# A change to a kernel

A Trainium2 kernel in raw Bass. Each change is traced through the code before it is run; then its result is given, and at the end why.

## The inputs

From the reference program:

~~~python
kernel_name = 'mk_adaln_attn_ffn_d1_seqx_r8_93ae92'
~~~

The reference program's inputs, by name, type and shape:

~~~text
x: float32 [128, 32, 128]
itok_B_0_2: int32 [128]
itok_B_0_63: int32 [128]
L0_cond_W1: float32 [128, 32]
L0_cond_b1: float32 [32]
L0_cond_v: float32 [32]
L0_attn_W_kv_down: float32 [128, 128]
L0_attn_W_k_up: float32 [128, 128]
L0_attn_W_v_up: float32 [128, 128]
L0_attn_W_q: float32 [128, 128]
L0_attn_W_q_rope: float32 [128, 32]
L0_attn_W_k_rope: float32 [128, 32]
L0_attn_W_o: float32 [128, 128]
L0_cond2_W: float32 [64, 128, 128]
L0_cond2_b: float32 [64, 128]
L0_ffn_gate_w: float32 [64, 128]
L0_ffn_gate_bias: float32 [64]
L0_ffn_We_gate: float32 [64, 128, 64]
L0_ffn_We_up: float32 [64, 128, 64]
L0_ffn_We_down: float32 [64, 64, 128]
L0_ffn_Ws_gate: float32 [128, 64]
L0_ffn_Ws_up: float32 [128, 64]
L0_ffn_Ws_down: float32 [64, 128]
~~~

## The kernel

This version passes the check below. Parts that the changes do not touch are left out, as marked.

~~~python
import numpy as np
import concourse.bass as bass
from concourse import mybir
from concourse.alu_op_type import AluOpType as ALU
from contextlib import ExitStack
F32 = mybir.dt.float32
F32R = mybir.dt.float32r
I32 = mybir.dt.int32
ACT = mybir.ActivationFunctionType
AX = mybir.AxisListType.X
P = 128
D = 128
SEQ = 32
NSEQ = 128
HEADS, HD = 16, 8
ROPE = 32
TOK = 512
NBLK = NSEQ * SEQ // TOK
TILES = TOK // P
SPT = P // SEQ
SPB = TOK // SEQ
CATS = 64
E, F = 64, 64
GROUPS, PER_GROUP, TOP_GROUPS, TOP_K = 8, 8, 4, 8
ROUTE_SCALE = 2.5
NPAIR = E // 2
UNITS = NPAIR + 1
ATT_SCALE = 1.0 / float(np.sqrt(HD + ROPE))
MASKED = -1.0e30
HG = 4
NG = HEADS // HG
VC = HD + 1
W_COLS, W_TOTAL = {}, 0
for _n, _w in (("kvT", D), ("q", D), ("k", D), ("v", D), ("kr", 2 * ROPE), ("o", D), ("qr", 2 * ROPE),
               ("w1", 32), ("b1", 1), ("vcol", 1), ("gate", E)):
    W_COLS[_n] = (W_TOTAL, _w)
    W_TOTAL += _w
C_COLS, C_TOTAL = {}, 0
for _n, _w in (("ident", P), ("head_of_group", HG), ("group", NG), ("causal", SEQ), ("neg0", SEQ), ("neg1", SEQ),
               ("neg2", SEQ), ("count", 3), ("rotary", SEQ), ("lower", GROUPS * GROUPS), ("index", 1)):
    C_COLS[_n] = (C_TOTAL, _w)
    C_TOTAL += _w
def shape_constants():
    c = np.zeros((P, C_TOTAL), np.float32)
    def col(name):
        a, w = C_COLS[name]
        return c[:, a:a + w]
    p = np.arange(P)
    j = (p % SEQ)[:, None]
    l = np.arange(SEQ)[None, :]
    col("ident")[:] = np.eye(P)
    col("head_of_group")[:] = (p % 32 // HD)[:, None] == np.arange(HG)
    col("group")[:] = (p // 32)[:, None] == np.arange(NG)
    col("causal")[:] = np.where(l <= j, 0.0, MASKED)
    for name, seen in (("neg0", l <= j), ("neg1", l >= j), ("neg2", l != j)):
        col(name)[:] = np.where(seen, 0.0, MASKED)
        col("count")[:, int(name[-1])] = seen.sum(1)
    inv = (1.0 / np.float32(10000.0) ** (np.arange(0, ROPE, 2, dtype=np.float32) / ROPE)).astype(np.float32)
    angle = np.outer(inv, np.arange(SEQ, dtype=np.float32)).astype(np.float32)
    half = p % ROPE % (ROPE // 2)
    sign = np.where(p % ROPE < ROPE // 2, -1.0, 1.0)[:, None]
    col("rotary")[:] = np.where((p < 2 * ROPE)[:, None], np.cos(angle)[half], np.sin(angle)[half] * sign)
    g = np.arange(GROUPS)
    col("lower")[:] = (g[None, :] < g[:, None]).reshape(1, -1)
    col("index")[:, 0] = p
    return c
def adaln_attention_moe(nc, x_tok, x_feat, prompt, cats, cond_w, cond_b, weights, consts, gate_bias,
                        we_gate, we_up, we_down, ws_gu, ws_down, out):
    ctx = ExitStack()
    with ctx:
        def sb(name, shape, dt=F32):
            return ctx.enter_context(nc.sbuf_tensor(name, shape, dt))
        def sem(name):
            return ctx.enter_context(nc.semaphore(name))
        w = sb("w", [P, W_TOTAL])
        c = sb("c", [P, C_TOTAL])
        W = {n: w[:, a:a + k] for n, (a, k) in W_COLS.items()}
        C = {n: c[:, a:a + k] for n, (a, k) in C_COLS.items()}
        wg_hi, wg_lo = sb("wg_hi", [P, UNITS, P], F32R), sb("wg_lo", [P, UNITS, P], F32R)
        wu_hi, wu_lo = sb("wu_hi", [P, NPAIR, P], F32R), sb("wu_lo", [P, NPAIR, P], F32R)
        wd_hi, wd_lo = sb("wd_hi", [P, UNITS, D], F32R), sb("wd_lo", [P, UNITS, D], F32R)
        k_w, v_w = sb("k_w", [P, D]), sb("v_w", [P, D])
        rope_w = sb("rope_w", [P, P])
        vrep = sb("vrep", [P, TILES, SEQ])
        gbias = sb("gbias", [P, E])
        cat_row = sb("cat_row", [CATS, NSEQ], I32)
        cat_bias = sb("cat_bias", [P, NSEQ])
        xf = sb("xf", [P, TOK])
        s_t = sb("s_t", [P, TILES, HEADS * SEQ])
        small = sb("small", [P, 16])
        h_feat = sb("h_feat", [P, TOK])
        q_grp = sb("q_grp", [P, NG, TOK])
        k_blk = sb("k_blk", [P, HG, TOK])
        wcat = k_blk[:, :, :].rearrange("p a b -> p (a b)").rearrange("p (s h) -> p s h", h=D)
        v_blk = sb("v_blk", [P, TILES, SPT, NG, HG * VC])
        pt_sb = sb("pt_sb", [P, 2, NG * P])
        rot = pt_sb[0:2 * ROPE]
        rope_sum = sb("rope_sum", [2 * ROPE, TOK])
        k_rope = sb("k_rope", [ROPE, TOK])
        rope_mask = sb("rope_mask", [P, TILES, SEQ])
        head_max = sb("head_max", [P, TILES, HEADS])
        rden = sb("rden", [P, TILES, HEADS])
        att = sb("att", [P, TILES, HEADS, HD])
        att_feat = h_feat
        x2_next = sb("x2_next", [P, TOK])
        c2_tok = att[:, :, :, :].rearrange("p t h d -> p (t h d)")
        c2 = sb("c2", [P, TOK])
        score = sb("score", [P, TILES, E])
        biased = sb("biased", [P, TILES, E])
        rt = sb("rt", [P, 3, TILES * E])
        best = sb("best", [P, TILES, 8])
# ... lines 112 to 115 left out
        NCW = 4
        NH = 3
# ... lines 118 to 122 left out
        stage = cwb
        xf_in = [k_blk[:, i, :] for i in range(4)] + [xf[:, :], x2_next[:, :], c2_tok, h_feat[:, :]]
        xt_in = [q_grp[:, i, :] for i in range(4)] + [act_w[:, 2, :], hid[:, 2, :], y[:, :],
                                                      rt[:, 0:2, :].rearrange("p a n -> p (a n)")]
        hidden = s_t[:, 0:2, :].rearrange("p a n -> p (a n)").rearrange("p (i n) -> p i n", n=P)
        pooled = s_t[:, 2:4, :]
        pool_pt = pt_sb[:, :, :].rearrange("p i (t s j) -> p i t s j", t=TILES, s=SPT)
        tiles32 = "p a (n l) -> p (a n) l"
        neg = act_w[:, 0:2, :].rearrange(tiles32, l=SEQ)
        pool_p = hid[:, 0:2, :].rearrange(tiles32, l=SEQ)
        mask_tmp = hid[:, 0:2, :].rearrange(tiles32, l=SEQ)
        stats = x2[:, 0:8 * NSEQ // SPT].rearrange("p (k n) -> p k n", k=8)
        pt_i = best[:, :, :].rearrange("p a n -> p (a n)")[:, 0:NSEQ // SPT].bitcast(I32)
        cat_table = c2[0:CATS, 0:D]
        onehot = c2[0:CATS, D:D + NSEQ]
        h_dram = nc.dram_tensor("pooled_scratch", [P, (NBLK + 1) * TOK], F32).ap()
        cw_dram = nc.dram_tensor("cw_scratch", [E, NSEQ * SEQ], F32).ap()
        def bank(name):
            return ctx.enter_context(nc.psum_tensor(name, [P, 512], F32))
        A0, A1, A2 = bank("A0"), bank("A1"), bank("A2")
        G = [bank("G0"), bank("G1")]
        U = [bank("U0"), bank("U1")]
        Y = bank("Y")
        S = {}
        for name in """consts_in xf_in0 xf_in1 xt_ps xt_ready stage_in0 stage_in1 stage_in2 stage_in3
                small_in split_hi split_lo setup fold_ps folded cat_ps cat_read hidden_ps tanh_done score_ps pool_sub pool_exp
                pool_prob pooled_ps pooled_ready h_stored0 h_stored1
                h_in res_in krope_in krope_ready wcat_in cw_stored y_free cwb_in0 cwb_in1 cwb_in2 cwb_in3
                q_ps rope_ps k_ps q_ready rot_ready rope_summed k_ready v_ps v_ready rope_score_ps rope_mask_ready
                score_tile_ps biased_tile sub_tile prob_tile probT_ps probT_ready av_ps att_ready attT_ps attT_ready
                wo_ps x2_ready c2tok_ps c2tok_ready c2_ps c2_ready gate_ps tanh_gate score_ready biased_ready cw_ready cwT_ps cwT_ready
                dve_chain c_hi_ready c_lo_ready x2_moved gate_done silu_done up_done weighted hid_ready hi_ready
                lo_ready shared_lo_ready down_done y_ready sum_free""".split():
            S[name] = sem(name)
        stage_in = [S[f"stage_in{i}"] for i in range(4)]
        cwb_in = [S[f"cwb_in{i}"] for i in range(4)]
        EXPS = 10
        LENT = EXPS + 1
        def gate_bank(p):
            return A0 if p == LENT else G[p % 2]
        def up_bank(p):
            return A2 if p == LENT else U[p % 2]
        def wait(eng, name, value):
            if not (isinstance(value, int) and value <= 0):
                eng.wait_ge(S[name], value)
        HALF = NBLK // 2
        CONSTS = 6 * 16
        NSPLIT = 24
        EARLY = 6
        SPLITS = {}
        for _i, _p in enumerate([4, 4, 5, 6, 7, 8, 9, 9, 11, 12, 14, 16, 20, 21, 21, 22, 22, 23, 23]):
            SPLITS.setdefault(_p, []).append(EARLY + _i)
        LATER = 16
        assert EARLY + _i == NSPLIT
        CHAIN_SETUP = 13
        CHAIN_POOL = 10
        CHAIN_BASE = CHAIN_SETUP + CHAIN_POOL
        CHAIN = 25
        CWT = 31
        WARM_LOADS, WARM_SOFTMAX, WARM_POOLED = 5, 16, 4
        WARM = {0: 10, 5: 4, 9: 12, 12: 3, 13: 3, 14: 3, 15: 3, 16: 3, 17: 3, 18: 4, 19: 3, 20: 3, 21: 34}
        block = ctx.enter_context(nc.Block())
        @block.sync
        def _(sp):
            for dst, src in ((c[:, :], consts), (w[:, :], weights), (pt_i, prompt),
                             (cat_row[:, :], cats.to_broadcast([CATS, NSEQ])), (cat_table, cond_b),
                             (gbias[:, :], gate_bias.to_broadcast([P, E]))):
                sp.dma_start(dst, src).then_inc(S["consts_in"], 16)
            def stage_load(i):
                if i >= 4:
                    sp.wait_ge(S["split_lo"], i - 3)
                if i < NSPLIT:
                    src = (we_gate, we_up, we_down)[i // 8][:, bass.ts(i % 8, TOK)]
                    sp.dma_start(stage[:, i % 4, :], src).then_inc(stage_in[i % 4], 16)
                else:
                    sp.dma_start(stage[:, 0, 0:2 * F], ws_gu).then_inc(stage_in[0], 16)
                    sp.dma_start(stage[0:F, 0, 2 * F:2 * F + D], ws_down).then_inc(S["small_in"], 16)
            kinds = []
            def attention_loads(p, blk):
                if p == 0:
                    wait(sp, "x2_ready", blk)
                    sp.dma_start(xf[:, :], x_feat[:, bass.ds(blk * TOK, TOK)]).then_inc(S["res_in"], 16)
                elif p == 4:
                    sp.wait_ge(S["rope_summed"], blk + 1)
                    sp.dma_start(k_rope[:, :], rope_sum[ROPE:2 * ROPE, :]).then_inc(S["krope_in"], 16)
                elif 9 <= p < 13:
                    if p == 9:
                        kinds.clear()
                    for s in range(4 * (p - 9), 4 * (p - 9) + 4):
                        kinds.append(sp.value_load(cat_row[0:1, bass.ds(blk * SPB + s, 1)], min_val=0, max_val=CATS - 1))
                elif 13 <= p < 17:
                    if p == 13:
                        sp.wait_ge(S["score_tile_ps"], blk * TILES + TILES)
                    for s in range(4 * (p - 13), 4 * (p - 13) + 4):
                        sp.dma_start(wcat[:, s, :], cond_w[bass.ds(kinds[s] * D, D), :]).then_inc(S["wcat_in"], 16)
                elif p == 21:
                    sp.wait_ge(S["wo_ps"], blk + 1)
                    sp.dma_start(h_feat[:, :], h_dram[:, bass.ds(blk * TOK + TOK, TOK)]).then_inc(S["h_in"], 16)
                elif p == 32:
                    sp.wait_ge(S["cwT_ready"], blk + 1)
                    dst = cw_dram[:, bass.ds(blk * TOK, TOK)].rearrange("e (u two n) -> e u two n", two=2, n=P)
                    for i in range(2):
                        sp.dma_start(dst[:, :, i, :], cw_feat[E * i:E * i + E, :].rearrange("e (u n) -> e u n", n=P))\
                            .then_inc(S["cw_stored"], 16)
            for j in range(2):
                for i in range(HALF * j, HALF * j + HALF):
                    sp.dma_start(xf_in[i], x_feat[:, bass.ts(i, TOK)]).then_inc(S[f"xf_in{j}"], 16)
            for i in range(4):
                stage_load(i)
            for i in range(1, NBLK):
                sp.wait_ge(S["pooled_ready"], i + 1)
                sp.dma_start(h_dram[:, bass.ts(i, TOK)], pooled[:, i % 2, :]).then_inc(S[f"h_stored{i % 2}"], 16)
                if i >= 2:
                    stage_load(i + 2)
            sp.dma_start(h_dram[:, bass.ts(NBLK, TOK)], pooled[:, 1, :]).then_inc(S["h_stored0"], 16)
            attention_loads(0, 0)
            for p in range(9, 13):
                attention_loads(p, 0)
            for i in range(NBLK + 2, 18):
                stage_load(i)
            for p in range(13, 17):
                attention_loads(p, 0)
            for i in range(2):
                sp.wait_ge(S[f"h_stored{i}"], 16 * HALF)
            attention_loads(21, 0)
            for i in range(18, NSPLIT + 1):
                stage_load(i)
            attention_loads(32, 0)
            def experts_loads(b, following):
                for p in range(UNITS):
                    if following is not None:
                        attention_loads(p, following)
                    if p < NPAIR:
                        sp.wait_ge(S["weighted"], (b + 1) * NPAIR + max(0, p - NCW + 1))
                        if p == 0:
                            sp.wait_ge(S["split_lo"], NSPLIT + 1)
                            sp.wait_ge(S["cw_stored"], (b + 1) * 32)
                        src = cw_dram[2 * p:2 * p + 2, bass.ds(b * TOK, TOK)].unsqueeze(0).to_broadcast([F, 2, TOK])
                        sp.dma_start(cwb[:, p % NCW, :], src).then_inc(cwb_in[p % NCW], 16)
            with sp.Fori(0, NBLK - 1) as b:
                experts_loads(b, b + 1)
            experts_loads(NBLK - 1, None)
            sp.wait_ge(S["h_in"], 16 * NBLK)
            sp.wait_ge(S["y_free"], 16 * NBLK + 16)
        @block.scalar
        def _(act):
            def attention_step(p, blk):
                if 1 <= p < 5:
                    if p == 1:
                        act.wait_ge(S["q_ps"], blk + 1)
                    nc.scalar.mul(q_grp[:, p - 1, :], A2[:, :], C["group"][:, p - 1:p]).then_inc(S["q_ready"], 1)
                elif 5 <= p < 9:
                    s = p - 5
                    if s == 0:
                        act.wait_ge(S["v_ps"], blk + 1)
                    for r in range(HG):
                        src = A0[32 * s:32 * s + 32, :].rearrange("p (t c r d) -> p t c r d", t=TILES, c=NG, r=HG)
                        dst = v_blk[32 * r:32 * r + 32, :, s, :, r * VC:r * VC + HD]
                        last = nc.scalar.copy(dst, src[:, :, :, r, :])
                    last.then_inc(S["v_ready"], 1)
                elif p == EXPS:
                    for t in range(TILES):
                        act.wait_ge(S["sub_tile"], blk * TILES + t + 1)
                        nc.scalar.activation(s_t[:, t, :], s_t[:, t, :], ACT.Exp, scale=ATT_SCALE)\
                            .then_inc(S["prob_tile"], 1)
                        if t == 2 and not isinstance(blk, int):
                            rounded(blk - 1, p)
                elif 12 <= p < 16:
                    t = p - 12
                    act.wait_ge(S["probT_ps"], blk * TILES + t + 1)
                    if t >= 2:
                        act.wait_ge(S["av_ps"], blk * TILES + t - 1)
                    nc.scalar.copy(pt_sb[:, t % 2, :], A1[:, :]).then_inc(S["probT_ready"], 1)
                elif p == 17:
                    act.wait_ge(S["attT_ps"], blk + 1)
                    nc.scalar.copy(att_feat[:, :], A1[:, :]).then_inc(S["attT_ready"], 1)
                elif p == 19:
                    act.wait_ge(S["c2tok_ps"], blk + 1)
                    nc.scalar.copy(c2_tok, A1[:, :]).then_inc(S["c2tok_ready"], 1)
                elif p == 21:
                    act.wait_ge(S["gate_ps"], blk + 1)
                    nc.scalar.activation(score[:, :, :].rearrange("p t e -> p (t e)"), A2[:, 0:TILES * E], ACT.Tanh,
                                         scale=0.5).then_inc(S["tanh_gate"], 1)
                    act.wait_ge(S["tanh_gate"], blk + 1)
                    nc.scalar.activation(score[:, :, :].rearrange("p t e -> p (t e)"),
                                         score[:, :, :].rearrange("p t e -> p (t e)"), ACT.Copy, bias=0.5,
                                         scale=0.5).then_inc(S["score_ready"], 1)
                elif p == CWT:
                    act.wait_ge(S["cwT_ps"], blk + 1)
                    wait(act, "cw_stored", blk * 32)
                    nc.scalar.copy(cw_feat[:, :], A0[:, 0:TOK // 2]).then_inc(S["cwT_ready"], 1)
            def switch(blk):
                wait(act, "gate_done", blk * UNITS)
                act.wait_ge(S["c2_ready"], blk + 1)
                nc.scalar.copy(c_hi[:, :], c2[:, :]).then_inc(S["c_hi_ready"], 1)
            def split(i):
                act.wait_ge(stage_in[i % 4], 16 * (i // 4 + 1))
                if i < NSPLIT:
                    hi = (wg_hi, wu_hi, wd_hi)[i // 8]
                    nc.scalar.copy(hi[:, 4 * (i % 8):4 * (i % 8) + 4, :].rearrange("p a b -> p (a b)"),
                                   stage[:, i % 4, :]).then_inc(S["split_hi"], 1)
                else:
                    act.wait_ge(S["small_in"], 16)
                    nc.scalar.copy(wg_hi[:, NPAIR, :], stage[:, 0, 0:2 * F])
                    nc.scalar.copy(wd_hi[0:F, NPAIR, :], stage[0:F, 0, 2 * F:2 * F + D]).then_inc(S["split_hi"], 1)
            act.sem_inc(S["y_free"], 16)
            act.wait_ge(S["consts_in"], CONSTS)
            act.wait_ge(S["fold_ps"], 1)
            nc.scalar.copy(k_w[:, :], A2[:, 0:D])
            nc.scalar.copy(v_w[:, :], A2[:, D:2 * D])
            for i in range(2):
                nc.scalar.copy(rope_w[:, 2 * ROPE * i:2 * ROPE * i + ROPE], W["qr"][:, bass.ts(i, ROPE)])
                last = nc.scalar.copy(rope_w[:, 2 * ROPE * i + ROPE:2 * ROPE * (i + 1)],
                                      A2[:, 2 * D + ROPE * i:2 * D + ROPE * (i + 1)])
            last.then_inc(S["folded"], 1)
            def pool_hidden(j):
                act.wait_ge(S["hidden_ps"], j + 1)
                nc.scalar.activation(hidden[:, HALF * j:HALF * j + HALF, :].rearrange("p i n -> p (i n)"), G[j][:, :],
                                     ACT.Tanh, bias=W["b1"]).then_inc(S["tanh_done"], 1)
            def turned(i):
                act.wait_ge(S["xt_ps"], i + 1)
                nc.scalar.copy(xt_in[i], (A0, A1)[i % 2][:, :]).then_inc(S["xt_ready"], 1)
            def pool_exp(j):
                act.wait_ge(S["pool_sub"], j + 1)
                part = pool_p[:, HALF * TILES * j:HALF * TILES * (j + 1), :]
                nc.scalar.activation(part, part, ACT.Exp).then_inc(S["pool_exp"], 1)
            pool_hidden(0)
            for i in range(HALF):
# ... lines 351 to 357 left out
            pool_exp(1)
            act.wait_ge(S["cat_ps"], 1)
            nc.scalar.copy(cat_bias[:, :], Y[:, 0:NSEQ]).then_inc(S["cat_read"], 1)
            for i in range(NBLK):
                act.wait_ge(S["pooled_ps"], i + 1)
                if i == 0:
                    nc.scalar.copy(h_feat[:, :], A0[:, :]).then_inc(S["pooled_ready"], 1)
                    split(0)
                    continue
                if i >= 3:
                    act.wait_ge(S[f"h_stored{i % 2}"], 16 * ((i - 1) // 2))
                nc.scalar.copy(pooled[:, i % 2, :], (A0, A1)[i % 2][:, :]).then_inc(S["pooled_ready"], 1)
                if i < EARLY:
                    split(i)
# ... lines 372 to 377 left out
            def silu(b, p):
                act.wait_ge(S["gate_done"], b * UNITS + p + 1)
                if p < NPAIR:
                    nc.scalar.activation(gate_bank(p)[:, :], gate_bank(p)[:, :], ACT.Silu).then_inc(S["silu_done"], 1)
                else:
                    act.wait_ge(S["hid_ready"], b * UNITS + p - NH + 1)
                    nc.scalar.activation(act_w[0:F, p % NH, :], gate_bank(p)[0:F, :], ACT.Silu)\
                        .then_inc(S["silu_done"], 1)
            def rounded(b, p):
                act.wait_ge(S["hid_ready"], b * UNITS + p + 1)
                n = P if p < NPAIR else F
                nc.scalar.copy(hid_hi[0:n, p % NH, :], hid[0:n, p % NH, :]).then_inc(S["hi_ready"], 1)
            def experts(b, following):
                for p in range(1, UNITS):
# ... lines 392 to 404 left out
                    if p == 4:
                        nc.scalar.copy(x2[:, :], x2_next[:, :]).then_inc(S["x2_moved"], 1)
                rounded(b, UNITS - 1)
                if following is not None:
# ... lines 409 to 417 left out
        def _(pool):
            def rope_add(blk):
                pool.wait_ge(S["rot_ready"], blk + 1)
                nc.gpsimd.tensor_add(rope_sum[:, :], rot[:, 0, :], rot[:, 1, :]).then_inc(S["rope_summed"], 1)
            def attention_step(p, blk):
                if 6 <= p < 10:
                    t = p - 6
                    pool.wait_ge(S["biased_tile"], blk * TILES + t + 1)
                    s = s_t[:, t, :].rearrange("p (h k) -> p h k", k=SEQ)
                    nc.gpsimd.tensor_sub(s, s, head_max[:, t, :].unsqueeze(2).to_broadcast([P, HEADS, SEQ]))\
                        .then_inc(S["sub_tile"], 1)
                elif p == 20:
                    pool.wait_ge(S["score_ready"], blk + 1)
                    nc.gpsimd.tensor_add(biased[:, :, :], score[:, :, :],
                                         gbias[:, :].unsqueeze(1).to_broadcast([P, TILES, E])).then_inc(S["biased_ready"], 1)
            def split(i):
                pool.wait_ge(S["split_hi"], i + 1)
                if i < NSPLIT:
                    hi, lo = ((wg_hi, wg_lo), (wu_hi, wu_lo), (wd_hi, wd_lo))[i // 8]
                    hi, lo = (a[:, 4 * (i % 8):4 * (i % 8) + 4, :].rearrange("p a b -> p (a b)") for a in (hi, lo))
                    nc.gpsimd.tensor_sub(lo, stage[:, i % 4, :], hi.bitcast(F32)).then_inc(S["split_lo"], 1)
                else:
                    nc.gpsimd.tensor_sub(wg_lo[:, NPAIR, :], stage[:, 0, 0:2 * F], wg_hi[:, NPAIR, :].bitcast(F32))
                    nc.gpsimd.tensor_sub(wd_lo[0:F, NPAIR, :], stage[0:F, 0, 2 * F:2 * F + D],
                                         wd_hi[0:F, NPAIR, :].bitcast(F32)).then_inc(S["split_lo"], 1)
            pool.memset(pool_pt[:, :, :, :, :], 0.0)
            nc.gpsimd.memset(v_blk[:, :, :, :, :], 0.0).then_inc(S["setup"], 1)
            pool.wait_ge(S["setup"], 1)
            v_ones = v_blk[:, :, :, :, :].rearrange("p t s c m -> p (t s c) m")
            for r in range(HG):
                last = nc.gpsimd.memset(v_ones[32 * r:32 * r + 32, :, r * VC + HD:r * VC + VC], 1.0)
            last.then_inc(S["setup"], 1)
            pool.wait_ge(S["setup"], 2)
            for i in range(EARLY):
                split(i)
            rope_add(0)
            for p in range(UNITS):
                attention_step(p, 0)
                for i in SPLITS.get(p, ()):
                    split(i)
            rope_add(1)
            def experts(b, following):
                for p in range(UNITS):
                    if p < NPAIR:
                        pool.wait_ge(S["hi_ready"], b * UNITS + p + 1)
                        nc.gpsimd.tensor_sub(hid_lo[:, p % NH, :], hid[:, p % NH, :],
                                             hid_hi[:, p % NH, :].bitcast(F32)).then_inc(S["lo_ready"], 1)
                    if following is not None:
                        attention_step(p, following)
                if following is not None:
                    rope_add(following + 1)
            with pool.Fori(0, NBLK - 1) as b:
                experts(b, b + 1)
            experts(NBLK - 1, None)
        @block.vector
        def _(dve):
            steps = [0]
            def chain(ins, blk):
                steps[0] += 1
                ins.then_inc(S["dve_chain"], 1)
                dve.wait_ge(S["dve_chain"], CHAIN_BASE + blk * CHAIN + steps[0])
            def rotate(blk):
                dve.wait_ge(S["rope_ps"], blk + 1)
                for i in range(2):
                    rows = slice(2 * ROPE * i, 2 * ROPE * (i + 1))
                    last = nc.vector.tensor_mul(
                        rot[:, i, :].rearrange("p (s t) -> p s t", t=SEQ),
                        A0[rows, :].rearrange("p (s t) -> p s t", t=SEQ),
                        C["rotary"][rows].unsqueeze(1).to_broadcast([2 * ROPE, SPB, SEQ]))
                last.then_inc(S["rot_ready"], 1)
            def after_chain(blk):
                dve.wait_ge(S["dve_chain"], CHAIN_BASE + blk * CHAIN + steps[0])
            def attention_step(p, blk):
                if p == 0:
                    steps[0] = 0
                elif 1 <= p < 5:
                    if p == 2 and isinstance(blk, int):
                        dve.wait_ge(S["rope_summed"], 1)
                        nc.vector.tensor_copy(k_rope[:, :], rope_sum[ROPE:2 * ROPE, :]).then_inc(S["krope_ready"], 1)
                    h = p - 1
                    if h == 0:
                        dve.wait_ge(S["k_ps"], blk + 1)
                    nc.vector.tensor_scalar(k_blk[:, h, :], A1[:, :], C["head_of_group"][:, h:h + 1], None, ALU.mult)\
                        .then_inc(S["k_ready"], 1)
                elif p == 5:
                    dve.wait_ge(S["rope_score_ps"], blk + 1)
                    nc.vector.tensor_add(rope_mask[:, :, :], A2[:, 0:TILES * SEQ].rearrange("p (t k) -> p t k", k=SEQ),
                                         C["causal"].unsqueeze(1).to_broadcast([P, TILES, SEQ]))\
                        .then_inc(S["rope_mask_ready"], 1)
                elif 6 <= p < 10:
                    t = p - 6
                    if t == 0:
                        dve.wait_ge(S["rope_mask_ready"], blk + 1)
                    dve.wait_ge(S["score_tile_ps"], blk * TILES + t + 1)
                    s = s_t[:, t, :].rearrange("p (h k) -> p h k", k=SEQ)
                    chain(nc.vector.tensor_add(s, (A2, A1)[t % 2][:, :].rearrange("p (h k) -> p h k", k=SEQ),
                                               rope_mask[:, t, :].unsqueeze(1).to_broadcast([P, HEADS, SEQ])), blk)
                    nc.vector.tensor_reduce(head_max[:, t, :], s, AX, ALU.max).then_inc(S["biased_tile"], 1)
                elif 13 <= p < 17:
                    t = p - 13
                    ps = (A0, A2)[t % 2][:, 0:HEADS * VC].rearrange("p (h m) -> p h m", m=VC)
                    dve.wait_ge(S["av_ps"], blk * TILES + t + 1)
                    chain(nc.vector.reciprocal(rden[:, t, :], ps[:, :, HD]), blk)
                    nc.vector.tensor_mul(att[:, t, :, :], ps[:, :, 0:HD],
                                         rden[:, t, :].unsqueeze(2).to_broadcast([P, HEADS, HD]))\
                        .then_inc(S["att_ready"], 1)
                elif p == 18:
                    wait(dve, "x2_moved", blk)
                    dve.wait_ge(S["res_in"], 16 * blk + 16)
                    dve.wait_ge(S["wo_ps"], blk + 1)
                    nc.vector.tensor_add(x2_next[:, :], A0[:, :], xf[:, :]).then_inc(S["x2_ready"], 1)
                elif p == 20:
                    dve.wait_ge(S["c2_ps"], blk + 1)
                    nc.vector.tensor_add(c2[:, :].rearrange("p (s t) -> p s t", t=SEQ),
                                         A0[:, :].rearrange("p (s t) -> p s t", t=SEQ),
                                         cat_bias[:, bass.ds(blk * SPB, SPB)].unsqueeze(2).to_broadcast([P, SPB, SEQ]))\
                        .then_inc(S["c2_ready"], 1)
                elif 22 <= p < 30:
                    routing(2 * (p - 22), blk)
            def attention_half_step(p, blk):
                if 23 <= p < 31:
                    routing(2 * (p - 23) + 1, blk)
            flat = biased[:, :, :].rearrange("p t (g e) -> p (t g) e", e=PER_GROUP)
            TG = TILES * GROUPS
            rest = rt[:, 0, :].rearrange("p (t e) -> p t e", e=E)
            TAKEN, NO_SCORE = -3.0e38, 3.0e38
            def sorted_pair(level, which):
                width, at = PER_GROUP >> (level + 1), TG * (PER_GROUP - (PER_GROUP >> level))
                return rt[:, which, at:at + TG * width].rearrange("p (n w) -> p n w", w=width)
            def merge(level):
                width = PER_GROUP >> (level + 1)
                v, low = sorted_pair(level - 1, 0), sorted_pair(level - 1, 1)
                nc.vector.tensor_tensor(sorted_pair(level, 0), v[:, :, 0:width], v[:, :, width:2 * width], ALU.max)
                nc.vector.tensor_tensor(sorted_pair(level, 1), v[:, :, 0:width], v[:, :, width:2 * width], ALU.min)
                return nc.vector.tensor_tensor(others(level), low[:, :, 0:width], low[:, :, width:2 * width], ALU.max)
            def others(level):
                width = PER_GROUP >> (level + 1)
                return rt[:, 2, 0:TG * width].rearrange("p (n w) -> p n w", w=width)
            def routing(step, blk):
                if step not in (0, 6, 8, 11, 12):
                    after_chain(blk)
                group_score, group_left = rt[:, 2, 64:64 + TG], rt[:, 2, 128:128 + TG]
                if step == 0:
                    dve.wait_ge(S["biased_ready"], blk + 1)
                    a, b = flat[:, :, 0:PER_GROUP // 2], flat[:, :, PER_GROUP // 2:PER_GROUP]
                    nc.vector.tensor_tensor(sorted_pair(0, 0), a, b, ALU.max)
                    last = nc.vector.tensor_tensor(sorted_pair(0, 1), a, b, ALU.min)
                elif step in (1, 3):
                    last = merge((step + 1) // 2)
                elif step in (2, 4):
                    low = sorted_pair(step // 2, 1)
                    last = nc.vector.tensor_tensor(low, low, others(step // 2), ALU.max)
                elif step == 5:
                    last = nc.vector.tensor_add(group_score, sorted_pair(2, 0)[:, :, 0], sorted_pair(2, 1)[:, :, 0])
                elif step == 6:
                    for t in range(TILES):
                        last = nc.vector.max(best[:, t, :], group_score[:, bass.ts(t, GROUPS)])
                elif step == 7:
                    last = nc.vector.memset(best[:, :, TOP_GROUPS:], NO_SCORE)
                elif step == 8:
                    for t in range(TILES):
                        part = bass.ts(t, GROUPS)
                        last = nc.vector.match_replace(group_left[:, part], best[:, t, :], group_score[:, part], TAKEN)
                elif step == 9:
                    last = nc.vector.tensor_scalar(group_left, group_left, TAKEN, MASKED, ALU.not_equal, ALU.mult)
                elif step == 10:
                    last = nc.vector.tensor_add(flat, flat, group_left.unsqueeze(2).to_broadcast([P, TG, PER_GROUP]))
                elif step == 11:
                    for t in range(TILES):
                        last = nc.vector.max(best[:, t, :], biased[:, t, :])
                elif step == 12:
                    for t in range(TILES):
                        last = nc.vector.match_replace(rest[:, t, :], best[:, t, :], biased[:, t, :], TAKEN)
                elif step == 13:
                    last = nc.vector.scalar_tensor_tensor(rt[:, 0, :], rt[:, 0, :], TAKEN,
                                                          score[:, :, :].rearrange("p t e -> p (t e)"),
                                                          ALU.is_equal, ALU.mult)
                elif step == 14:
                    last = nc.vector.tensor_reduce(small[:, 0:TILES], rest, AX, ALU.add)
                elif step == 15:
                    chain(nc.vector.tensor_scalar(small[:, 0:TILES], small[:, 0:TILES], 1e-20, 1.0 / ROUTE_SCALE,
                                                  ALU.add, ALU.mult), blk)
                    chain(nc.vector.reciprocal(small[:, 4:4 + TILES], small[:, 0:TILES]), blk)
                    nc.vector.tensor_mul(cw[:, :, :], rest, small[:, 4:4 + TILES].unsqueeze(2)
                                         .to_broadcast([P, TILES, E])).then_inc(S["cw_ready"], 1)
                    assert steps[0] == CHAIN, steps[0]
                    return
                steps[0] += 1
                last.then_inc(S["dve_chain"], 1)
                if step + 1 in (6, 8, 11, 12):
                    after_chain(blk)
            def setup(ins):
                steps[0] += 1
                ins.then_inc(S["dve_chain"], 1)
                dve.wait_ge(S["dve_chain"], steps[0])
# ... lines 613 to 638 left out
            def half(a, j):
                return a[:, HALF * TILES * j:HALF * TILES * (j + 1)]
            def over_row(a):
                return a.unsqueeze(2).to_broadcast([P, HALF * TILES, SEQ])
            for j in range(2):
                part = half(pool_p, j)
                dve.wait_ge(S["score_ps"], j + 1)
                setup(nc.vector.tensor_add(part, U[j][:, :].rearrange("p (n l) -> p n l", l=SEQ), half(neg, j)))
                setup(nc.vector.tensor_reduce(half(largest, j), part, AX, ALU.max))
                nc.vector.tensor_sub(part, part, over_row(half(largest, j))).then_inc(S["pool_sub"], 1)
            dve.wait_ge(S["setup"], 2)
            for j in range(2):
                part = half(pool_p, j)
                dve.wait_ge(S["pool_exp"], j + 1)
                setup(nc.vector.tensor_reduce(half(total, j), part, AX, ALU.add))
                setup(nc.vector.tensor_mul(half(total, j), half(total, j), half(count[0], j)))
# ... lines 655 to 674 left out
            def switch(blk):
                dve.wait_ge(S["c_hi_ready"], blk + 1)
                nc.vector.tensor_sub(c_lo[:, :], c2[:, :], c_hi[:, :].bitcast(F32)).then_inc(S["c_lo_ready"], 1)
            switch(0)
            rotate(1)
            def experts(b, following):
                for p in range(UNITS):
# ... lines 682 to 691 left out
                    else:
                        dve.wait_ge(S["down_done"], b * UNITS + p - NH + 1)
                    n, up = (P, up_bank(p)[:, :]) if p < NPAIR else (F, gate_bank(p)[F:2 * F, :])
                    nc.vector.tensor_mul(hid[0:n, p % NH, :], act_w[0:n, p % NH, :], up).then_inc(S["hid_ready"], 1)
                    if following is not None:
# ... lines 697 to 707 left out
                dve.wait_ge(S["y_ready"], b + 1)
                dve.sem_inc(S["sum_free"], 1)
            with dve.Fori(0, NBLK - 1) as b:
                experts(b, b + 1)
            experts(NBLK - 1, None)
        @block.tensor
        def _(pe):
            def mm(dst, lhsT, rhs, **k):
                k.setdefault("start", True)
                k.setdefault("stop", True)
                return nc.tensor.matmul(dst, lhsT, rhs, **k)
            def first_products(blk):
                if isinstance(blk, int) and blk == 0:
                    pe.wait_ge(S["pooled_ready"], NBLK)
                else:
                    pe.wait_ge(S["h_in"], blk * 16)
                wait(pe, "cwT_ready", blk)
                mm(A0[:, :], rope_w[:, :], h_feat[:, :]).then_inc(S["rope_ps"], 1)
                mm(A1[:, :], k_w[:, :], h_feat[:, :]).then_inc(S["k_ps"], 1)
                mm(A2[:, :], W["q"], h_feat[:, :]).then_inc(S["q_ps"], 1)
            def attention_step(p, blk):
                if p == UNITS - 1:
                    first_products(blk + 1)
                elif p == 2:
                    pe.wait_ge(S["rot_ready"], blk + 1)
                    for t in range(TILES - 1):
                        mm(A0[:, bass.ts(t, P)], h_feat[:, bass.ts(t, P)], v_w[:, :])
                elif p == 5:
                    pe.wait_ge(S["q_ready"], blk * NG + NG)
                    if isinstance(blk, int):
                        pe.wait_ge(S["krope_ready"], 1)
                    else:
                        pe.wait_ge(S["krope_in"], blk * 16)
                    t = TILES - 1
                    last = mm(A0[:, bass.ts(t, P)], h_feat[:, bass.ts(t, P)], v_w[:, :])
                    last.then_inc(S["v_ps"], 1)
                    for s in range(SPB):
                        t, r = divmod(s, SPT)
                        last = mm(A2[32 * r:32 * r + 32, bass.ts(t, SEQ)], rope_sum[0:ROPE, bass.ts(s, SEQ)],
                                  k_rope[:, bass.ts(s, SEQ)])
                    last.then_inc(S["rope_score_ps"], 1)
                elif 6 <= p < 10:
                    t = p - 6
                    if t == 0:
                        pe.wait_ge(S["rope_mask_ready"], blk + 1)
                        pe.wait_ge(S["k_ready"], blk * HG + HG)
                    elif t >= 2:
                        pe.wait_ge(S["biased_tile"], blk * TILES + t - 1)
                    for g in range(NG):
                        for r in range(SPT):
                            tok = bass.ts(t * SPT + r, SEQ)
                            last = mm((A2, A1)[t % 2][32 * r:32 * r + 32, bass.ts(g, P)], q_grp[:, g, tok], k_blk[:, :, tok])
                    last.then_inc(S["score_tile_ps"], 1)
                if 12 <= p < 16:
                    t = p - 12
                    pe.wait_ge(S["prob_tile"], blk * TILES + t + 1)
                    if t == 0:
                        pe.wait_ge(S["biased_tile"], blk * TILES + TILES)
                    else:
                        pe.wait_ge(S["probT_ready"], blk * TILES + t)
                    for g in range(NG):
                        last = nc.tensor.transpose(A1[:, bass.ts(g, P)], s_t[:, t, bass.ts(g, P)], C["ident"])
                    last.then_inc(S["probT_ps"], 1)
                if 13 <= p < 17:
                    t = p - 13
                    pe.wait_ge(S["probT_ready"], blk * TILES + t + 1)
                    if t == 0:
                        if isinstance(blk, int):
                            pe.wait_ge(S["v_ready"], TILES)
                        else:
                            pe.wait_ge(S["weighted"], blk * NPAIR + LENT + 1)
                    elif t == 1 and not isinstance(blk, int):
                        pe.wait_ge(S["hid_ready"], (blk - 1) * UNITS + LENT + 1)
                    elif t >= 2:
                        pe.wait_ge(S["att_ready"], blk * TILES + t - 1)
                    for g in range(NG):
                        for r in range(SPT):
                            last = mm((A0, A2)[t % 2][32 * r:32 * r + 32, bass.ts(g, HG * VC)],
                                      pt_sb[:, t % 2, g * P + 32 * r:g * P + 32 * r + 32], v_blk[:, t, r, g, :])
                    last.then_inc(S["av_ps"], 1)
                elif p == 17:
                    pe.wait_ge(S["att_ready"], blk * TILES + TILES)
                    for t in range(TILES):
                        last = nc.tensor.transpose(A1[:, bass.ts(t, P)], att[:, t, :, :].rearrange("p h d -> p (h d)"),
                                                   C["ident"])
                    last.then_inc(S["attT_ps"], 1)
                elif p == 18:
                    pe.wait_ge(S["attT_ready"], blk + 1)
                    mm(A0[:, :], W["o"], att_feat[:, :]).then_inc(S["wo_ps"], 1)
                elif p == 19:
                    pe.wait_ge(S["x2_ready"], blk + 1)
# ... lines 799 to 806 left out
                        last = nc.tensor.transpose(A0[:, bass.ts(t, P)], c2_tok[:, bass.ts(t, D)], C["ident"])
# ... lines 808 to 820 left out
            first, width = W_COLS["k"][0], 2 * D + 2 * ROPE
            mm(A2[:, 0:width], W["kvT"], w[:, first:first + width]).then_inc(S["fold_ps"], 1)
            def warm(n):
                for _ in range(n):
                    mm(Y[:, 0:P], C["ident"], C["ident"])
            def pool_hidden(j):
                pe.wait_ge(S[f"xf_in{j}"], 16 * HALF)
                for i in range(HALF):
                    for t in range(TILES):
                        last = mm(G[j][32 * t:32 * t + 32, bass.ts(i, P)], W["w1"], xf_in[HALF * j + i][:, bass.ts(t, P)])
                last.then_inc(S["hidden_ps"], 1)
            def pool_scores(j):
                pe.wait_ge(S["tanh_done"], j + 1)
                dst = U[j][:, :].rearrange("p (i t l) -> p i t l", t=TILES, l=SEQ)
                for t in range(TILES):
                    for s in range(SPT):
                        last = mm(dst[32 * s:32 * s + 32, :, t, :], vrep[:, t, :],
                                  hidden[:, HALF * j:HALF * j + HALF, bass.ts(s, SEQ)])
                last.then_inc(S["score_ps"], 1)
            def turn(i):
                if i >= 2:
                    pe.wait_ge(S["xt_ready"], i - 1)
                for t in range(TILES):
                    last = nc.tensor.transpose((A0, A1)[i % 2][:, bass.ts(t, P)], xf_in[i][:, bass.ts(t, P)], C["ident"])
                last.then_inc(S["xt_ps"], 1)
# ... lines 846 to 857 left out
            warm(WARM_SOFTMAX)
            mm(Y[:, 0:NSEQ], cat_table, onehot).then_inc(S["cat_ps"], 1)
            pe.wait_ge(S["xt_ready"], NBLK)
            for i in range(NBLK):
# ... lines 862 to 867 left out
                last.then_inc(S["pooled_ps"], 1)
            pe.wait_ge(S["folded"], 1)
            pe.wait_ge(S["cat_read"], 1)
            pe.wait_ge(S["setup"], 2)
            warm(WARM_POOLED)
            first_products(0)
            for p in range(UNITS):
                attention_step(p, 0)
                warm(WARM.get(p, 0))
            pe.wait_ge(S["split_lo"], LATER)
            def three(dst, w_hi, w_lo, m_hi, m_lo, first, final):
                mm(dst, w_hi, m_hi, start=first, stop=False)
                mm(dst, w_lo, m_hi, start=False, stop=False)
                return mm(dst, w_hi, m_lo, start=False, stop=final)
            def experts(b, following):
                pe.wait_ge(S["c_lo_ready"], b + 1)
                def down(p):
                    n = P if p < NPAIR else F
                    if p < NPAIR:
                        pe.wait_ge(S["lo_ready"], b * NPAIR + p + 1)
                    else:
                        pe.wait_ge(S["shared_lo_ready"], b + 1)
                    if p == 0:
                        pe.wait_ge(S["split_lo"], NSPLIT + 1)
                        pe.wait_ge(S["sum_free"], b + 1)
                    three(Y[:, :], wd_hi[0:n, p, :], wd_lo[0:n, p, :], hid_hi[0:n, p % NH, :], hid_lo[0:n, p % NH, :],
                          p == 0, p == UNITS - 1).then_inc(S["down_done"], 1)
                for p in range(UNITS):
# ... lines 896 to 898 left out
                    elif p >= 2:
                        pe.wait_ge(S["weighted"], (b + 1) * NPAIR + (p - 3 if p == LENT + 2 else p - 1))
                    three(gate_bank(p)[:, :], wg_hi[:, p, :], wg_lo[:, p, :], c_hi[:, :], c_lo[:, :], True, True)\
                        .then_inc(S["gate_done"], 1)
                    if p >= NH:
                        down(p - NH)
                    if p < NPAIR:
# ... lines 906 to 908 left out
                        elif p >= 2:
                            pe.wait_ge(S["hid_ready"], b * UNITS + (p - 3 if p == LENT + 2 else p - 1))
                        three(up_bank(p)[:, :], wu_hi[:, p, :], wu_lo[:, p, :], c_hi[:, :], c_lo[:, :], True, True)\
                            .then_inc(S["up_done"], 1)
# ... lines 913 to 920 left out
def kernel(x, itok_B_0_2, itok_B_0_63, L0_cond_W1, L0_cond_b1, L0_cond_v, L0_attn_W_kv_down, L0_attn_W_k_up,
# ... lines 922 to 926 left out
    def swapped(a):
        a = np.asarray(a)
        return np.concatenate([a, a[:, ROPE // 2:], a[:, :ROPE // 2]], 1)
    def experts_in(a):
        a = np.asarray(a).reshape(NPAIR, 2, D, F)
        return np.ascontiguousarray(np.transpose(a, (2, 0, 3, 1)).reshape(D, E * F))
    def experts_out(a):
        a = np.asarray(a).reshape(NPAIR, 2, F, D)
        return np.ascontiguousarray(np.transpose(a, (2, 1, 0, 3)).reshape(2 * F, NPAIR * D))
    tokens = np.asarray(x).reshape(NSEQ * SEQ, D)
    arrays = {
# ... lines 938 to 943 left out
        "weights": np.concatenate([np.asarray(a) for a in (
            np.asarray(L0_attn_W_kv_down).T, L0_attn_W_q, L0_attn_W_k_up, L0_attn_W_v_up, swapped(L0_attn_W_k_rope),
            L0_attn_W_o, swapped(L0_attn_W_q_rope), L0_cond_W1, np.tile(np.asarray(L0_cond_b1), TILES)[:, None],
            np.tile(np.asarray(L0_cond_v), TILES)[:, None], np.asarray(L0_ffn_gate_w).T)], 1),
# ... lines 948 to 957 left out
    for name, a in arrays.items():
        a = np.ascontiguousarray(a)
        feeds[f"in_{name}"] = a
        args.append(nc.dram_tensor(f"in_{name}", a.shape, mybir.dt.from_np(a.dtype), kind="ExternalInput").ap())
    result = nc.dram_tensor("out_feat", (D, NSEQ * SEQ), F32, kind="ExternalOutput").ap()
# ... lines 963 to 966 left out
~~~

## The check

Each version is built for the chip and then run in the instruction-level simulator with its race detector on. The run must end, and the outputs must be finite and agree with the reference within bounds. A version can fail by a data race, a semaphore race, a deadlock, NaN or inf, wrong values, a read of memory that it has not written, or a refusal by the build. The simulator fills memory that was never written with NaN and refuses most reads of bytes that still belong to an earlier tile.

## Change 1, to the kernel above

~~~diff
--- before.py
+++ after.py
@@ -36,7 +36,7 @@
     W_COLS[_n] = (W_TOTAL, _w)
     W_TOTAL += _w
 C_COLS, C_TOTAL = {}, 0
-for _n, _w in (("ident", P), ("head_of_group", HG), ("group", NG), ("causal", SEQ), ("neg0", SEQ), ("neg1", SEQ),
+for _n, _w in (("ident", P), ("head_of_group", HG), ("causal", SEQ), ("neg0", SEQ), ("neg1", SEQ),
                ("neg2", SEQ), ("count", 3), ("rotary", SEQ), ("lower", GROUPS * GROUPS), ("index", 1)):
     C_COLS[_n] = (C_TOTAL, _w)
     C_TOTAL += _w
@@ -50,7 +50,6 @@
     l = np.arange(SEQ)[None, :]
     col("ident")[:] = np.eye(P)
     col("head_of_group")[:] = (p % 32 // HD)[:, None] == np.arange(HG)
-    col("group")[:] = (p // 32)[:, None] == np.arange(NG)
     col("causal")[:] = np.where(l <= j, 0.0, MASKED)
     for name, seen in (("neg0", l <= j), ("neg1", l >= j), ("neg2", l != j)):
         col(name)[:] = np.where(seen, 0.0, MASKED)
@@ -90,6 +89,7 @@
         small = sb("small", [P, 16])
         h_feat = sb("h_feat", [P, TOK])
         q_grp = sb("q_grp", [P, NG, TOK])
+        q_sb = q_grp[:, 0, :]
         k_blk = sb("k_blk", [P, HG, TOK])
         wcat = k_blk[:, :, :].rearrange("p a b -> p (a b)").rearrange("p (s h) -> p s h", h=D)
         v_blk = sb("v_blk", [P, TILES, SPT, NG, HG * VC])
@@ -145,7 +145,7 @@
         Y = bank("Y")
         S = {}
         for name in """consts_in xf_in0 xf_in1 xt_ps xt_ready stage_in0 stage_in1 stage_in2 stage_in3
-                small_in split_hi split_lo setup fold_ps folded cat_ps cat_read hidden_ps tanh_done score_ps pool_sub pool_exp
+                small_in split_hi split_lo setup score_bank_free fold_ps folded cat_ps cat_read hidden_ps tanh_done score_ps pool_sub pool_exp
                 pool_prob pooled_ps pooled_ready h_stored0 h_stored1
                 h_in res_in krope_in krope_ready wcat_in cw_stored y_free cwb_in0 cwb_in1 cwb_in2 cwb_in3
                 q_ps rope_ps k_ps q_ready rot_ready rope_summed k_ready v_ps v_ready rope_score_ps rope_mask_ready
@@ -267,10 +267,9 @@
         @block.scalar
         def _(act):
             def attention_step(p, blk):
-                if 1 <= p < 5:
-                    if p == 1:
-                        act.wait_ge(S["q_ps"], blk + 1)
-                    nc.scalar.mul(q_grp[:, p - 1, :], A2[:, :], C["group"][:, p - 1:p]).then_inc(S["q_ready"], 1)
+                if p == 1:
+                    act.wait_ge(S["q_ps"], blk + 1)
+                    nc.scalar.copy(q_sb, A2[:, :]).then_inc(S["q_ready"], 1)
                 elif 5 <= p < 9:
                     s = p - 5
                     if s == 0:
@@ -733,7 +732,7 @@
                     for t in range(TILES - 1):
                         mm(A0[:, bass.ts(t, P)], h_feat[:, bass.ts(t, P)], v_w[:, :])
                 elif p == 5:
-                    pe.wait_ge(S["q_ready"], blk * NG + NG)
+                    pe.wait_ge(S["q_ready"], blk + 1)
                     if isinstance(blk, int):
                         pe.wait_ge(S["krope_ready"], 1)
                     else:
@@ -753,10 +752,12 @@
                         pe.wait_ge(S["k_ready"], blk * HG + HG)
                     elif t >= 2:
                         pe.wait_ge(S["biased_tile"], blk * TILES + t - 1)
-                    for g in range(NG):
-                        for r in range(SPT):
-                            tok = bass.ts(t * SPT + r, SEQ)
-                            last = mm((A2, A1)[t % 2][32 * r:32 * r + 32, bass.ts(g, P)], q_grp[:, g, tok], k_blk[:, :, tok])
+                    pe.sem_inc(S["score_bank_free"], 1)
+                    for r in range(SPT):
+                        tok = bass.ts(t * SPT + r, SEQ)
+                        for g in range(NG):
+                            rows = slice(32 * g, 32 * g + 32)
+                            last = mm((A2, A1)[t % 2][32 * r:32 * r + 32, bass.ts(g, P)], q_sb[rows, tok], k_blk[rows, :, tok])
                     last.then_inc(S["score_tile_ps"], 1)
                 if 12 <= p < 16:
                     t = p - 12
~~~

### Trace

1. The hunks in the diff's order.
- `C_COLS` loses `group` (4 columns), so later constants move down by 4 columns.
- `shape_constants` loses the fill of `group`.
- `q_sb = q_grp[:, 0, :]` is a new alias, shape [128, 512]; nothing is allocated.
- Semaphore `score_bank_free` is added.
- ScalarE: four masked multiplies of A2 become one copy into `q_sb`; `q_ready` rises by 1 per block instead of 4.
- TensorE at p == 5: the wait becomes `blk + 1`.
- TensorE at p 6..9: a `sem_inc` is added, the loops become r outer and g inner, and both operands are cut to `rows = slice(32 * g, 32 * g + 32)`. Outputs stay in A2/A1, partitions 32r..32r+31, columns 128g..128g+127.

2. Constants. Does any printed line still read `C["group"]`? Its only printed use was the removed `nc.scalar.mul`. Names resolve through `C_COLS`, and the array and tile both take their width from `C_TOTAL`, so the shift is consistent. Some lines are left out; the verdict does not rest on them.

3. Semaphore counts for q. Block 0: `act.wait_ge(S["q_ps"], 1)`, the copy, `q_ready` = 1; TensorE waits for 1. Block 3: the wait is 4 and four copies have been made. Block 7, the last: the wait is 8, met by the eighth copy. The `if p == 1 ... elif 5 <= p < 9` chain leaves p = 2, 3, 4 without an ACT attention step, and no printed wait needs the old count of 4 per block. The count closes.

4. A2 and `q_sb` reuse. A2 is next written by the rope-score matmuls at p == 5, after `pe.wait_ge(S["q_ready"], blk + 1)`, hence after the copy has read the bank. The next write of `q_sb` follows `q_ps` of the next block. That increment sits on a matmul issued at p == 32, after the score matmuls of p 6..9; the Trainium skill's TensorE page says matmuls start and complete in program order, so those reads are over. Slot 0 of `q_grp` also serves as `xt_in[0]` during pooling; the block 0 copy comes after `first_products(0)`, which waits for `pooled_ready` = 8. No stale read arises here.

5. Arithmetic. Is the mask still present in some form? Previously `q_grp[:, g, :]` was zero outside partitions 32g..32g+31, and the contraction ran over 128 rows. Now the contraction covers only those rows. `k_blk[:, h, :]` still carries `head_of_group`, so head h of group g sums its 8 rows and the other 24 rows give zeros. Output column 128g + 32h + l is the same layout as before. With g = 2, r = 1, t = 0: rows 64..95, tokens 32..63, output A2[32:64, 256:384]. The intended values are right.

6. Operand legality. The stationary operand is [32, 32] and the moving one [32, 4, 32]; both start at 0, 32, 64 or 96, and the output starts at 32r. These are legal tile positions (32g, 32r). The output is 128 fp32 columns inside one 2 KiB bank. Nothing here asks for a build refusal.

7. The new `pe.sem_inc(S["score_bank_free"], 1)`. Who waits on it? No printed line does. It goes up once per score tile, 32 times in all. With no waiter it cannot deadlock or be met by a wrong increment, but it also orders nothing. It stands before the 16 matmuls and not between them.

8. Concurrency inside the new loop. For t = 0, r = 0 the instructions are:
- g = 0: row tile 0, column tile 0, A2[0:32, 0:128]
- g = 1: row tile 32, column tile 0, A2[0:32, 128:256]
- g = 2: row tile 64, column tile 0, A2[0:32, 256:384]
- g = 3: row tile 96, column tile 0, A2[0:32, 384:512]

All four write one bank and one quadrant from four different row tiles. Is in-order completion enough to separate the writes? The TensorE page describes matmuls on distinct row groups as running concurrently, with starts about 4 ns apart. Starts and ends stay in order, but the streams overlap, so A2 is written from several row tiles at once.

9. What that overlap means. The PSUM page of the Trainium skill states that different row tiles cannot access one bank at the same time and that software must synchronise them. It reports that two such writes into one bank × quadrant raise `PSUM_COLLISION`, with error 1004 at four or more fp32 columns per matmul. Here each writes 128 columns. Disjoint columns are no defence, since the conflict is per bank × quadrant and not per address.

10. Search for a closing line. Inside `for r in range(SPT)` and `for g in range(NG)` there is no wait; the only increment is `last.then_inc(S["score_tile_ps"], 1)` after all 16. The waits in front (`rope_mask_ready`, `k_ready`, `biased_tile`) separate this tile from earlier work only, not its 16 matmuls from each other. The previous code did not meet this: each score matmul contracted over all 128 partitions, so there was one row tile. The suspicion stays open and becomes the finding. It recurs for each r, for t = 1 in A1, and for every block.

11. Do other printed matmuls mix row tiles in one bank? The rope score uses `rope_sum[0:ROPE]`, always row tile 0, with r changing only the column tile. AV and pooling-hidden matmuls use all 128 rows. So the score loop is the only place in the printed code where sub-array row tiles share a bank, and it first runs in block 0 at p == 6.

12. Weighing. Counts, reuse, layout and arithmetic hold. The fault is the set of unordered writes from row tiles 0, 32, 64 and 96 into one quadrant of A2, later of A1. It is met on every schedule that lets the row tiles overlap, which is the engine's normal behaviour. The remaining doubt is whether the race detector treats two writes of the same engine as ordered by its queue; if so, values would be correct and the version would pass. The forecast is a PSUM bank conflict reported as a data race, at the first score tile.

Verdict before the run: it fails with a data race (chance of passing: 35 in 100).

### Result

The version failed with a data race.

~~~text
PsumBankConflict: PSUM bank conflict (core 0): PE WRITE(A2) and the earlier PE WRITE(A2) both use PSUM bank 2, partitions 0-31, and nothing orders them: the earlier instruction is PE instruction #193 and engine PE is only synchronized with PE instructions through #188. PSUM collision: two Tensor Engine matmuls from different row tiles (stationary operands at SBUF partitions 0 and 32, tiling mode 32x32) write the same PSUM bank quadrant (partitions 0-31 and 0-31) without ordering. The PE array runs different row tiles of one tiling mode concurrently; on trn2 this is NRT error 1004 (PSUM_COLLISION) at 4 or more fp32 columns per matmul and silently wrong sums at 1-2 columns.
Prior Instruction I-3249 :  PE Matmult out=[dt.float32@A2_set:[[512, 32], [1, 128]]] in=[dt.float32@k_blk_set:[[2048, 32], [512, 4], [1, 32]], dt.float32@q_grp_set:[[2048, 32], [1, 32]]] start_tensor_calc=True stop_tensor_calc=True tile_size=(32, 32) tile_position=(0, 0) 
Current Instruction I-3250 :  PE Matmult out=[dt.float32@A2_set+128:[[512, 32], [1, 128]]] in=[dt.float32@k_blk_set+65536:[[2048, 32], [512, 4], [1, 32]], dt.float32@q_grp_set+65536:[[2048, 32], [1, 32]]] start_tensor_calc=True stop_tensor_calc=True tile_size=(32, 32) tile_position=(32, 0) 
Prior Instruction Traceback:
  File
~~~

## Trying a fix

Steps 8 to 10 found this fault: I-3249 is g = 0, position (0, 0), and I-3250 is g = 1, position (32, 0), both on A2 partitions 0-31. A completion wait between row tiles is needed; with g outer, three per score tile suffice.

~~~diff
--- before.py
+++ after.py
@@ -753,10 +753,13 @@
                     elif t >= 2:
                         pe.wait_ge(S["biased_tile"], blk * TILES + t - 1)
-                    pe.sem_inc(S["score_bank_free"], 1)
-                    for r in range(SPT):
-                        tok = bass.ts(t * SPT + r, SEQ)
-                        for g in range(NG):
-                            rows = slice(32 * g, 32 * g + 32)
+                    for g in range(NG):
+                        rows = slice(32 * g, 32 * g + 32)
+                        if g > 0:
+                            pe.wait_ge(S["score_bank_free"], blk * (TILES * (NG - 1)) + t * (NG - 1) + g)
+                        for r in range(SPT):
+                            tok = bass.ts(t * SPT + r, SEQ)
                             last = mm((A2, A1)[t % 2][32 * r:32 * r + 32, bass.ts(g, P)], q_sb[rows, tok], k_blk[rows, :, tok])
+                        if g < NG - 1:
+                            last.then_inc(S["score_bank_free"], 1)
                     last.then_inc(S["score_tile_ps"], 1)
                 if 12 <= p < 16:
~~~

Each row tile now starts after the previous one's last matmul has completed. The four matmuls between waits share a row tile and write different quadrants. The count grows by 3 per score tile: block 0, t = 0 waits for 1 and 2, and block 7, t = 3, g = 3 waits for 96, the total. Reuse of a bank by a later tile is ordered through biased_tile. The remaining risk is a hidden fault in a left-out line, which seems small. Chance of passing: 89 in 100.

The patched version passed the check.

The run confirms that the waits satisfy the check and the outputs stay right; the patched version was not run on a chip. It cures the fault and keeps the single copy and 32-row operands. It gives up overlap between row tiles within a score tile. The forecast's "block 0, t = 0 waits for 1 and 2" is short by one: `g > 0` gives 1, 2 and 3. The code shows no other printed place to mend.

## Why change 1 failed

Writes from different row tiles of one tiling mode into one PSUM bank quadrant need an order that the queue does not give; the PSUM page of the Trainium skill and the message both say so. Before the change, each score matmul contracted over all 128 partitions, so there was one row tile. A chip would be harmed: the page gives measured error 1004 at widths this loop exceeds. This kernel on a chip: not run.

The trace in hindsight. Steps 8 to 10 decided it, and they hold. Step 7's 32 increments recount as 4 tiles × 8 blocks; the patched version has 96, each carried by a matmul, and TensorE waits on them. The doubt in step 12 is settled: the checker does not take two TensorE writes into one PSUM bank quadrant as ordered by the queue when they come from different row tiles of one tiling mode. The failing run stopped at its first conflict, so those for later g and r, for A1 and for later blocks follow from the code alone. Step 2 on other uses of `C["group"]` covers printed lines only, as it says; the passing run met no fault from one. No second fault showed.

To carry over. When a matmul with a masked full contraction is replaced by 32-row operand slices, list the row tile, bank and output quadrant of each neighbouring matmul; different row tiles of one tiling mode into one bank quadrant need ordering by a completion wait or an explicit drain, even at disjoint columns.
